# A change to a kernel

A Trainium2 kernel in raw Bass. Each change is traced through the code before it is run; then its result is given, and at the end why.

## The inputs

From the reference program:

~~~python
kernel_name = 'mk_audio_tower_d1_tok_audfeat512_r4_9bf9b0'
~~~

The reference program's inputs, by name, type and shape:

~~~text
x: float32 [32, 256, 64]
L0_tok_kernel: float32 [9, 64, 128]
L0_tok_bias: float32 [128]
L0_attn_in_proj_w: float32 [128, 644]
L0_attn_conv_w: float32 [384, 1, 4]
L0_attn_conv_b: float32 [384]
L0_attn_dt_bias: float32 [4]
L0_attn_A_log: float32 [4]
L0_attn_D_skip: float32 [4]
L0_attn_norm_w: float32 [256]
L0_attn_out_proj_w: float32 [256, 128]
L0_ffn_ln_in_g: float32 [128]
L0_ffn_ln_in_b: float32 [128]
L0_ffn_router_w: float32 [128, 16]
L0_ffn_router_b: float32 [16]
L0_ffn_ew1: float32 [16, 128, 512]
L0_ffn_eb1: float32 [16, 512]
L0_ffn_ew2: float32 [16, 512, 128]
L0_ffn_eb2: float32 [16, 128]
L0_ffn_sw1: float32 [128, 256]
L0_ffn_sb1: float32 [256]
L0_ffn_sw2: float32 [256, 128]
L0_ffn_sb2: float32 [128]
L0_ffn_ff_ln_g: float32 [128]
L0_ffn_ff_ln_b: float32 [128]
L0_ffn_ff_w1: float32 [128, 512]
L0_ffn_ff_b1: float32 [512]
L0_ffn_ff_w2: float32 [512, 128]
L0_ffn_ff_b2: float32 [128]
~~~

## The kernel

This version passes the check below. Parts that the changes do not touch are left out, as marked.

~~~python
import concourse.bass as bass
from concourse import mybir
from collections import namedtuple
from contextlib import ExitStack
Unit = namedtuple("Unit", "u n q")
def skewed(eng, body, units, turns=2):
    def unit(i, c):
        return Unit(turns * i + c, i + c // turns, c % turns)
    body(unit(0, 0), None, None)
    body(unit(0, 1), unit(0, 0), None)
    for c in range(turns):
        body(unit(0, c + 2), unit(0, c + 1), unit(0, c))
# ... lines 13 to 20 left out
def streamed(eng, step, units, turns=2):
    def unit(i, c):
        return Unit(turns * i + c, i + c // turns, c % turns)
    for c in range(turns):
        step(unit(0, c))
    with eng.Fori(1, units // turns) as i:
        for c in range(turns):
            step(unit(i, c))
    for c in range(units // turns * turns, units):
        step(unit(0, c))
# ... lines 31 to 51 left out
def audio_tower(nc, x2, tok_kernel, tok_bias, in_proj, conv_w, conv_b, dt_bias, A_log, D_skip, norm_w,
# ... lines 53 to 59 left out
    AX = mybir.AxisListType
    ds = bass.ds
    SEQS, LIN, CIN, TAPS = 32, 256, 64, 9
    L = LIN - TAPS + 1
    F = 128
    CH = L // 2
    UNITS = SEQS // 2
    NCH = 2 * SEQS
    UT = 2 * L
    NH, HD, NS = 4, 64, 64
# ... lines 70 to 72 left out
    E, DH, DSH = 16, 512, 256
    NF = DH // 128
# ... lines 75 to 78 left out
    T = SEQS * L
    BLK = 128
    NBLK = (2 * T) // BLK + E
    NBLK += NBLK % 2
    SLOTS = NBLK * BLK
    CB = E + 1
    NO_ROW = float(1 << 20)
    EXP1 = 2.718281828459045
    x_slots = nc.dram_tensor("x_slots", (SLOTS, F + 1), fp32, kind="Internal").ap()
    y_tokens = nc.dram_tensor("y_tokens", (CH * 2 * NCH, F), fp32, kind="Internal").ap()
    ctx = ExitStack()
    with ctx:
        def sb(name, shape, dt=fp32):
            return ctx.enter_context(nc.sbuf_tensor(name, shape, dt))
        def sem(name):
            return ctx.enter_context(nc.semaphore(name))
        ident = sb("ident", [128, 128])
        ones_col = sb("ones_col", [128, 1])
        minus_half = sb("minus_half", [128, 64])
# ... lines 98 to 110 left out
        lng = sb("lng", [128, 1])
        lnb = sb("lnb", [128, 1])
        rw = sb("rw", [128, E])
        rb = sb("rb", [CH, E])
        w_s1 = sb("w_s1", [128, DSH])
        b_s1 = sb("b_s1", [128, 2])
        w_s2 = sb("w_s2", [128, 2, F])
        w_e2b = sb("w_e2b", [CB, F])
        fg = sb("fg", [128, 1])
        fbb = sb("fbb", [128, 1])
        w_f1 = sb("w_f1", [128, DH])
        b_f1 = sb("b_f1", [128, NF])
        w_f2 = sb("w_f2", [128, NF, F])
        b_e1 = sb("b_e1", [128, E * NF])
# ... lines 125 to 127 left out
        COMB = sb("COMB", [CH, NCH * CB])
        VAL = sb("VAL", [CH, 2, NCH])
        IDX = sb("IDX", [128, NCH, 2], i32)
        idx_st = [sb(f"idx_st{q}", [128, 8], i32) for q in range(2)]
        EOFF = sb("EOFF", [1, NBLK], i32)
        cumP = sb("cumP", [128, E])
        block_no = sb("block_no", [1, NBLK])
# ... lines 135 to 139 left out
        b_f2 = sb("b_f2", [CH, F])
        Hb = sb("Hb", [CH, NCH * F])
        ARENA = 36600
        arena = sb("arena", [128, ARENA])
        pos = [0]
        def take(parts, *shape):
            n = 1
            for k in shape:
                n *= k
            v = arena[0:parts, pos[0]:pos[0] + n]
            pos[0] += n
            assert pos[0] <= ARENA, pos[0]
            if len(shape) == 2:
                v = v.rearrange("p (a b) -> p a b", b=shape[1])
            if len(shape) == 3:
                v = v.rearrange("p (a b c) -> p a b c", b=shape[1], c=shape[2])
            return v
        pos[0] = 0
        x_all = take(128, 2 * SEQS, CIN)
        x_sq = take(128, 2 * SEQS, CIN)
        sq = take(128, 2 * SEQS)
# ... lines 161 to 171 stand in the diff
        pos[0] = 0
        xin = [take(128, 4, 128) for _ in range(2)]
        xT = take(128, 4 * 128)
        v_s = take(CH, 4 * F)
        v_t = take(CH, 4 * F)
# ... lines 177 to 209 left out
        ee2 = take(CH, 16)
        pos[0] = max(pos[0], 14800)
        diag2 = take(CH, 2, L)
        tokw = take(128, 5, F)
        w_in = take(F, 644)
# ... lines 215 to 220 stand in the diff
        MOE = HHT[0:CH, :]
        after_phase_a = pos[0]
        EW = DH + NF
        w1 = take(128, E * EW)
        w2 = take(128, E * EW)
        staging_at = pos[0]
        pos[0] = after_phase_a
        LG = take(CH, NCH * E)
        r12 = take(CH, NCH)
        r1p = take(CH, NCH)
        nmr = take(CH, NCH)
# ... lines 232 to 237 stand in the diff
        mask = take(CH, NCH * E // 2).bitcast(bf16)
        sml_blocks = take(1, NBLK)
        assert pos[0] <= staging_at
        pos[0] = staging_at
        x_st = [take(128, 4, 2, F + 1) for _ in range(2)]
        comb_st = take(CH, 4, CB)
        combT = take(CB, UT)
        SH = take(128, 2, UT)
        pos[0] = staging_at
        pos[0] = 0
# ... lines 248 to 254 left out
        pos[0] = 0
# ... lines 256 to 262 left out
        pos[0] = staging_at
        outb = [take(CH, 4 * F) for _ in range(2)]
        rest2 = take(CH, 4 * F)
        psum = ctx.enter_context(nc.psum_tensor("psum", [128, 8, 512], fp32))
        chain_count = {}
        def link(eng, counter, ins):
# ... lines 269 to 279 stand in the diff
        dve_step = sem("dve_step")
        pool_turns = sem("pool_turns")
        bands_ready = sem("bands_ready")
        squares_ready = sem("squares_ready")
        row_squares_ready = sem("row_squares_ready")
        windows_ready = sem("windows_ready")
        wsq_ready = sem("wsq_ready")
        wnorm_ready = sem("wnorm_ready")
        a_ready = sem("a_ready")
        def rows(v, parts):
            return v.rearrange("(a n) -> a n", a=1).partition_broadcast(parts) if len(v.shape) == 1 else v
# ... lines 291 to 297 stand in the diff
                sp.dma_start(tokb[:, :], rows(tok_bias, CH)).then_inc(ld_tok, 16)
                for dst, src in ((w_in, in_proj), (cw, rows(conv_w, 128)), (cb[:, :], conv_b),
                                 (dtb[:, :], rows(dt_bias, CH)), (a_log[:, :], rows(A_log, CH)),
                                 (d_col[0:64, :], rows(D_skip[0:4:2], 64)),
                                 (d_col[64:128, :], rows(D_skip[1:4:2], 64)), (nw[:, :], norm_w),
# ... lines 303 to 329 stand in the diff
                nc.gpsimd.memset(IDX[:, :, :], 1 << 20)
                nc.gpsimd.memset(COMB[:, :], 0.25)
                nc.gpsimd.memset(ones_sq[:, :], 1.0)
                nc.gpsimd.memset(band, 1.0)
# ... lines 334 to 336 left out
                link(pool, pool_step, nc.gpsimd.iota(iota_i, pattern=[[-1, E]], base=E, channel_multiplier=0))
# ... lines 338 to 355 left out
                                                       pattern=[[1, CH]], channel_multiplier=-1)
                last.then_inc(bands_ready, 1)
                nc.gpsimd.affine_select(out=diag2[:, :, 0:CH], in_=diag2[:, :, 0:CH],
                                        compare_op=ALU.not_equal, fill=1.0, base=0,
# ... lines 360 to 367 stand in the diff
                for j in range(3, -1, -1):
# ... lines 369 to 376 stand in the diff
                pe.wait_ge(bands_ready, 1)
                pe.wait_ge(ld_tok, 48)
                sqv = sq.rearrange("p (b j) -> p j b", j=2)
                for c in range(2):
                    for j in range(2):
                        last = nc.tensor.matmul(psum[0:CH, 0, c * SEQS:(c + 1) * SEQS],
                                                band[:, 2 * j + c, :], sqv[:, j, :],
                                                start=(j == 0), stop=(j == 1))
                last.then_inc(windows_ready, 1)
            @block.vector
            def _(dve):
                nc.vector.memset(hnT[0], 0.0)
                nc.vector.memset(keep[:, :], 1.0)
# ... lines 390 to 405 stand in the diff
                                        0.0, None, ALU.max).then_inc(wsq_ready, 1)
                dve.wait_ge(wnorm_ready, 1)
                nc.vector.tensor_scalar(wmix, wnorm, 1.0, None, ALU.is_lt)
                link(dve, dve_step, nc.vector.tensor_scalar(small, wnorm, TOK_EPS, None, ALU.add))
                link(dve, dve_step, nc.vector.reciprocal(wsq, small))
                link(dve, dve_step, nc.vector.tensor_scalar(small, wmix, -1.0, 1.0, ALU.mult, ALU.add))
                link(dve, dve_step, nc.vector.tensor_tensor(wsq, wsq, small, ALU.mult))
                link(dve, dve_step, nc.vector.tensor_tensor(wsq, wsq, wmix, ALU.add))
# ... lines 414 to 419 left out
        s = {n: sem("a_" + n) for n in names.split()}
        S = namedtuple("S", s)(**s)
        x_in = (S.x_in0, S.x_in1)
        def stepper(eng, counter):
# ... lines 424 to 426 left out
            def step(ins):
                at[0] = at[0] + 1
                ins.then_inc(counter, 1)
                eng.wait_ge(counter, at[0])
            return begin, step
        bank_of = (2, 3, 2, 2, 3)
        with nc.Block() as block:
            x2t = x2.rearrange("(n p) c -> p n c", p=128)
            @block.sync
            def _(sp):
# ... lines 437 to 443 stand in the diff
                    pe.wait_ge(x_in[a.q], 16 * (a.n + 1))
                    later(pe, S.hnT_ready, a.u)
                    for j in range(4):
                        last = nc.tensor.transpose(psum[:, 0, j * 128:(j + 1) * 128], xin[a.q][:, j, :],
# ... lines 448 to 528 left out
                def mix(c, b):
# ... lines 530 to 533 left out
                    else:
                        pe.wait_ge(S.t_ready, w)
# ... lines 536 to 576 left out
            def _(act):
                def x_copy(a):
                    act.wait_ge(S.xT_psum, a.u + 1)
                    later(act, S.conv_done, a.u)
                    nc.scalar.activation(xT, psum[:, 0, :], ACT.Copy).then_inc(S.xT_ready, 1)
# ... lines 582 to 585 left out
                def relu(a):
                    act.wait_ge(S.biased, a.u + 1)
                    nc.scalar.activation(Hb[:, ds(4 * F * a.u, 4 * F)], v_b, ACT.Relu).then_inc(S.h_ready, 1)
                def hnT_copy(a):
                    act.wait_ge(S.hnT_psum, a.u + 1)
                    later(act, S.ip_ready, 5 * (a.u - 1))
                    nc.scalar.activation(hnT[a.q][:, :, PADL:],
                                         psum[:, 0, 0:UT].rearrange("p (b t) -> p b t", b=2),
                                         ACT.Copy).then_inc(S.hnT_ready, 1)
# ... lines 595 to 608 left out
                def square(c, b):
# ... lines 610 to 612 left out
                    nc.scalar.activation(Sq[:, :, b * L:(b + 1) * L], Yg[:, :, b * L:(b + 1) * L],
                                         ACT.Square).then_inc(S.sq_ready, 1)
# ... lines 615 to 626 left out
            def _(pool):
# ... lines 628 to 635 left out
                def exp_of(b):
                    pool.wait_ge(S.nab_ready, b.u + 1)
                    nc.gpsimd.tensor_tensor(ee, euler[0:CH, :], nab, ALU.pow).then_inc(S.exp_ready, 1)
# ... lines 639 to 648 left out
                def gate(c, b):
                    pool.wait_ge(S.t_ready, 2 * c.u + b + 1)
# ... lines 651 to 656 left out
                def rr_of(c):
                    pool.wait_ge(S.ms_ready, c.u + 1)
                    nc.gpsimd.tensor_tensor(rr, ms, minus_half[0:CH, 0:4], ALU.pow).then_inc(S.rr_ready, 1)
# ... lines 660 to 674 left out
            def _(dve):
# ... lines 676 to 701 left out
                def dt_first(b):
                    dve.wait_ge(S.pd_ready, b.u + 1)
                    ins = nc.vector.tensor_tensor(uu.rearrange("p (j h) -> p j h", h=NH),
                                                  psum[0:CH, 3, :].rearrange("p (j n) -> p j n", n=128)[:, :, 124:128],
                                                  dtb[:, :].unsqueeze(1).broadcast_to([CH, 4, NH]), ALU.add)
                    ins.then_inc(S.dtu_ready, 1)
# ... lines 708 to 711 left out
                def dt_rest(b):
                    dve.wait_ge(S.exp_ready, b.u + 1)
# ... lines 714 to 718 left out
                    src, dst = pa, pb
                    for k in (13, 11, 9, 7, 5, 3):
                        own(nc.vector.scalar_tensor_tensor(dst, src, 1.0 / k, s2, ALU.add, ALU.mult))
                        src, dst = dst, src
# ... lines 723 to 747 left out
                def decayed_scores(c, b):
# ... lines 749 to 754 left out
                    nc.vector.tensor_tensor(M1, L1, psum[0:CH, 4, L:L + CH].unsqueeze(1)
                                            .broadcast_to([CH, NH, CH]), ALU.mult).then_inc(S.m_ready, 1)
                def skip_add(c, b):
# ... lines 758 to 765 left out
                    last.then_inc(S.t_ready, 1)
                def residual(c):
# ... lines 768 to 772 left out
                    for j in range(4):
                        row = Hb[:, ds(4 * F * c.u + j * F, F)]
# ... lines 775 to 788 left out
                def body(a, b, c):
# ... lines 790 to 803 left out
                    if c:
                        residual(c)
                        own_begin((a.u + 1 if a else UNITS) + 13 * (b.u + 1 if b else UNITS) + 2 * c.u)
                        new_stats(c)
                skewed(dve, body, UNITS)
        names = ("var_ready r1_ready t_ready r2_ready xnr_ready xnr_used xT_psum hhT_ready hhT_copied "
                 "lg_psum lg_ready dve_own based")
        B = namedtuple("B", names)(*[sem("b_" + n) for n in names.split()])
# ... lines 812 to 832 stand in the diff
                    later(dve, B.xT_psum, a.u - 1)
                    for j in range(4):
                        last = nc.vector.tensor_scalar(xnr[a.q][:, j, :], Hb[:, ds(4 * F * a.u + j * F, F)],
                                                       MV[:, ds(4 * a.u + j, 1), 0], r12[:, ds(4 * a.u + j, 1)],
                                                       ALU.subtract, ALU.mult)
                    last.then_inc(B.xnr_ready, 1)
                def affine(b):
                    dve.wait_ge(B.xT_psum, b.u + 1)
                    later(dve, B.hhT_copied, b.u - 1)
                    later(dve, B.lg_psum, b.u - 1)
                    nc.vector.tensor_scalar(hhT[b.q], psum[:, b.q, 0:UT], lng[:, 0:1], lnb[:, 0:1], ALU.mult,
                                            ALU.add).then_inc(B.hhT_ready, 1)
                def logits(c):
                    dve.wait_ge(B.lg_psum, c.u + 1)
                    nc.vector.tensor_tensor(LG[:, ds(4 * E * c.u, 4 * E)].rearrange("p (j e) -> p j e", e=E),
                                            psum[0:CH, 2 + c.q, 0:4 * E].rearrange("p (j e) -> p j e", e=E),
                                            rb[:, :].unsqueeze(1).broadcast_to([CH, 4, E]),
                                            ALU.add).then_inc(B.lg_ready, 1)
                def body(a, b, c):
                    if a: normed(a)
                    if b: affine(b)
                    if c: logits(c)
# ... lines 855 to 866 stand in the diff
                                                 bias=nmr[:, ds(4 * a.u + j, 1)])
                    if b:
                        act.wait_ge(B.hhT_ready, b.u + 1)
                        nc.scalar.activation(HHT[:, ds(512 * b.u, UT)], hhT[b.q], ACT.Copy)\
                            .then_inc(B.hhT_copied, 1)
                skewed(act, body, UNITS)
            @block.tensor
            def _(pe):
                def body(a, b, c):
                    if b:
                        pe.wait_ge(B.xnr_ready, b.u + 1)
                        later(pe, B.hhT_ready, b.u - 1)
                        for j in range(4):
                            last = nc.tensor.transpose(psum[:, b.q, j * CH:(j + 1) * CH], xnr[b.q][:, j, :],
                                                       ident[0:CH, 0:CH])
                        last.then_inc(B.xT_psum, 1)
                    if c:
                        pe.wait_ge(B.hhT_ready, c.u + 1)
                        later(pe, B.lg_ready, c.u - 1)
                        for j in range(4):
                            last = nc.tensor.matmul(psum[0:CH, 2 + c.q, j * E:(j + 1) * E],
                                                    hhT[c.q][:, j * CH:(j + 1) * CH], rw[:, :],
                                                    start=True, stop=True)
                        last.then_inc(B.lg_psum, 1)
                skewed(pe, body, UNITS)
        names = ("diff_ready exp_ready mask_ready ranks_ready pool_own lg2_ready")
        R = namedtuple("R", names)(*[sem("r_" + n) for n in names.split()])
        with nc.Block() as block:
            ge = lambda v: v.rearrange("p (g e) -> p g e", e=E)
            Dg, Ex, Key, Oh1, Lg2, Oh2, Wk, TE, CUM = [ge(v[0:CH, :]) for v in big]
# ... lines 897 to 899 left out
            over_e = lambda v: v.unsqueeze(2).broadcast_to([CH, NCH, E])
            each_g = lambda v: v.unsqueeze(1).broadcast_to([CH, NCH, E])
            m1, k1, m2, rs, e1, e2 = row
            @block.scalar
            def _(act):
                act.wait_ge(R.diff_ready, 1)
                nc.scalar.activation(Ex, Dg, ACT.Exp, scale=1.0 / TEMP).then_inc(R.exp_ready, 1)
            @block.tensor
            def _(pe):
                pe.wait_ge(R.mask_ready, 1)
                for k in range(2):
                    nc.tensor.matmul(psum[0:CH, k, :], tri[:, :], mask[:, k * 512:(k + 1) * 512],
                                     start=True, stop=True)
                    last = nc.tensor.matmul(psum[:, 2 + k, :], ones_sq[:, :], mask[:, k * 512:(k + 1) * 512],
                                            start=True, stop=True)
                last.then_inc(R.ranks_ready, 1)
            @block.vector
            def _(dve):
                def step(ins):
                    link(dve, dve_step, ins)
                V = nc.vector
                step(V.tensor_reduce(m1, LGg, AX.X, ALU.max))
                V.tensor_tensor(Dg, LGg, over_e(m1), ALU.subtract).then_inc(R.diff_ready, 1)
                step(V.tensor_tensor(Key, LGg, over_e(m1), ALU.is_equal))
                step(V.tensor_tensor(Key, Key, each_g(rev_iota[0:CH, :]), ALU.mult))
                step(V.tensor_reduce(k1, Key, AX.X, ALU.max))
                step(V.tensor_tensor(Oh1, each_g(rev_iota[0:CH, :]), over_e(k1), ALU.is_equal))
                step(V.scalar_tensor_tensor(Lg2, Oh1, -3.0e38, LGg, ALU.mult, ALU.add))
                step(V.tensor_reduce(m2, Lg2, AX.X, ALU.max))
                step(V.tensor_tensor(Key, Lg2, over_e(m2), ALU.is_equal))
                step(V.tensor_tensor(Key, Key, each_g(rev_iota[0:CH, :]), ALU.mult))
# ... lines 931 to 948 stand in the diff
                prev, cnt, blocks, t0, t1, base = sml[0:6]
                ends = CUMe[:, :, NCH - 1]
                step(V.memset(prev, 0.0))
                step(V.tensor_copy(prev[:, 1:E], ends[:, 0:E - 1]))
# ... lines 953 to 958 left out
                step(V.scalar_tensor_tensor(base, t0, float(BLK), prev, ALU.mult, ALU.subtract))
                step(V.tensor_tensor(CUMe, CUMe, TEe, ALU.subtract))
                step(V.tensor_tensor(CUMe, CUMe, base.unsqueeze(2).broadcast_to([128, E, NCH]), ALU.add))
                step(V.tensor_tensor(Lg2, psum[0:CH, 0:2, :].rearrange("p k (g e) -> p (k g) e", e=E),
                                     CUMe[0:CH].rearrange("p e g -> p g e"), ALU.add))
                step(V.tensor_tensor(Wk, Oh1, Lg2, ALU.mult))
                step(V.tensor_reduce(m1, Wk, AX.X, ALU.add))
                V.tensor_copy(IDX[0:CH, :, 0], m1)
# ... lines 967 to 987 stand in the diff
                    sp.dma_start(w2[:, e * EW:e * EW + DH].rearrange("p (c d) -> p c d", d=F),
                                 ew2[e].rearrange("(c p) d -> p c d", p=128)).then_inc(C.wload, 16)
                sp.wait_ge(C.wload, 16 * (E + 1))
# ... lines 991 to 998 stand in the diff
                    nc.gpsimd.memset(x_st[q].rearrange("p j k f -> p (j k f)"), 0.0)\
                        .then_inc(staged[q], 1)
                last_slot = pool.to_reg(SLOTS - 1)
                def scatter(u):
                    pool.wait_ge(staged[u.q], u.n + 2)
                    pool.sem_inc(pool_turns)
# ... lines 1005 to 1012 left out
                for q in range(2):
                    pool.wait_ge(scattered[q], 16 * 8 * (UNITS // 2))
            @block.scalar
            def _(act):
                def stage(u):
                    if not isinstance(u.n, int) or u.n > 0:
                        act.wait_ge(scattered[u.q], 128 * u.n)
                    if isinstance(u.n, int) and u.n == 0:
                        act.wait_ge(staged[u.q], 1)
                        act.wait_ge(C.ids_ready, 1)
# ... lines 1023 to 1031 left out
                def body(a, b, c):
                    if a: stage(a)
                    if b:
                        act.wait_ge(C.up_psum, b.u + 1)
# ... lines 1036 to 1039 left out
                        last.then_inc(C.up_used, 1)
                skewed(act, body, UNITS)
            @block.tensor
            def _(pe):
                def body(a, b, c):
                    if b:
# ... lines 1046 to 1049 left out
                        last.then_inc(C.up_psum, 1)
                        pe.wait_ge(C.comb_ready, b.u + 1)
# ... lines 1052 to 1055 left out
                        last.then_inc(C.comb_psum, 1)
                        pe.wait_ge(C.up_used, b.u + 1)
                        pe.wait_ge(C.combT_ready, b.u + 1)
                        later(pe, C.moe_ready, b.u)
                        for j in range(4):
                            o = psum[0:CH, 3, j * F:(j + 1) * F]
                            t = slice(j * CH, (j + 1) * CH)
                            for k in range(2):
                                nc.tensor.matmul(o, SH[:, k, t], w_s2[:, k, :], start=(k == 0), stop=False)
                            last = nc.tensor.matmul(o, combT[:, t], w_e2b[:, :], start=False, stop=True)
                        last.then_inc(C.down_psum, 1)
# ... lines 1067 to 1072 stand in the diff
                        nc.vector.tensor_copy(comb_st.rearrange("p j e -> p (j e)"),
                                              COMB[:, ds(4 * CB * b.u, 4 * CB)]).then_inc(C.comb_ready, 1)
                        dve.wait_ge(C.comb_psum, b.u + 1)
                        later(dve, C.down_psum, b.u)
                        nc.vector.tensor_copy(combT, psum[0:CB, 2, 0:UT]).then_inc(C.combT_ready, 1)
                    if c:
                        dve.wait_ge(C.down_psum, c.u + 1)
                        nc.vector.tensor_copy(MOE[:, ds(512 * c.u, 512)], psum[0:CH, 3, :])\
                            .then_inc(C.moe_ready, 1)
                skewed(dve, body, UNITS)
        names = ("xb0 xb1 xb2 xb3 xT_psum hT_ready w1_ready up_psum eh_ready down_psum yo_ready "
                 "row_ready yst0 yst1 yst2 yst3")
        X = namedtuple("X", names)(*[sem("x_" + n) for n in names.split()])
        x_here = (X.xb0, X.xb1, X.xb2, X.xb3)
        y_stored = (X.yst0, X.yst1, X.yst2, X.yst3)
        with nc.Block() as block:
            @block.sync
            def _(sp):
                def load(t):
                    later(sp, X.xT_psum, t.u - 3)
                    later(sp, X.row_ready, t.u - 3)
                    sp.dma_start(xb[t.q], x_slots[ds(BLK * t.u, BLK), :]).then_inc(x_here[t.q], 16)
                streamed(sp, load, NBLK, 4)
            @block.tensor
            def _(pe):
                def body(a, b, c):
                    if b:
                        pe.wait_ge(X.w1_ready, b.u + 1)
                        pe.wait_ge(X.hT_ready, b.u + 1)
# ... lines 1102 to 1106 left out
                        last.then_inc(X.up_psum, 1)
                    if a:
                        pe.wait_ge(x_here[a.q], 16 * (a.n + 1))
                        later(pe, X.hT_ready, a.u - 1)
                        nc.tensor.transpose(psum[:, a.q % 2, 0:BLK], xb[a.q][:, 0:F], ident[:, :])\
                            .then_inc(X.xT_psum, 1)
                    if c:
                        at = pe.value_load(EOFF[0:1, ds(c.u, 1)], min_val=0, max_val=(E - 1) * EW)
                        pe.wait_ge(X.eh_ready, c.u + 1)
# ... lines 1116 to 1121 left out
                        last.then_inc(X.down_psum, 1)
                skewed(pe, body, NBLK, 4)
            @block.scalar
            def _(act):
                def body(a, b, c):
                    if b:
                        act.wait_ge(X.up_psum, b.u + 1)
                        later(act, X.down_psum, b.u - 1)
                        for k in range(NF):
                            last = nc.scalar.activation(EHT[b.q % 2][:, k * 128:(k + 1) * 128],
                                                        psum[:, 2 + b.q % 2, k * 128:(k + 1) * 128],
                                                        ACT.Silu, bias=w1_blk[b.q][:, DH + k:DH + k + 1])
                        last.then_inc(X.eh_ready, 1)
                    if c:
                        act.wait_ge(X.down_psum, c.u + 1)
                        later(act, y_stored[c.q], 16 * c.n)
                        nc.scalar.activation(YO[c.q], psum[:, 4 + c.q % 2, 0:F], ACT.Copy)\
                            .then_inc(X.yo_ready, 1)
                skewed(act, body, NBLK, 4)
            @block.gpsimd
            def _(pool):
                last_row = pool.to_reg(CH * 2 * NCH - 1)
                def scatter(t):
                    pool.wait_ge(X.row_ready, t.u + 1)
                    pool.sem_inc(pool_turns)
                    pool.wait_ge(X.yo_ready, t.u + 1)
                    pool.sem_inc(pool_turns)
                    nc.gpsimd.indirect_dma_start(
                        out=y_tokens, out_offset=bass.IndirectOffsetOnAxis(ap=y_row[t.q], axis=0),
                        in_=YO[t.q], in_offset=None, bounds_check=last_row, oob_is_err=False)\
                        .then_inc(y_stored[t.q], 16)
                streamed(pool, scatter, NBLK, 4)
                for q in range(4):
                    pool.wait_ge(y_stored[q], 16 * (NBLK // 4))
            @block.vector
            def _(dve):
                def prepare(t):
                    at = dve.value_load(EOFF[0:1, ds(t.u, 1)], min_val=0, max_val=(E - 1) * EW)
                    later(dve, X.eh_ready, t.u - 3)
                    nc.vector.tensor_copy(w1_blk[t.q], w1[:, ds(at, EW)]).then_inc(X.w1_ready, 1)
                    dve.wait_ge(X.xT_psum, t.u + 1)
                    later(dve, X.up_psum, t.u - 1)
                    nc.vector.tensor_scalar(hT[t.q % 2], psum[:, t.q % 2, 0:BLK], lng[:, 0:1],
                                            lnb[:, 0:1], ALU.mult, ALU.add).then_inc(X.hT_ready, 1)
                    later(dve, y_stored[t.q], 16 * t.n)
                    nc.vector.tensor_copy(y_row[t.q], xb[t.q][:, F:F + 1]).then_inc(X.row_ready, 1)
                streamed(dve, prepare, NBLK, 4)
        names = ("y0 y1 h_ready mixed ve_ready rs_ready fh_ready fhT_psum fhT_ready "
                 "up_psum up_used down_psum rest_ready out_ready st0 st1 own dve_own")
        D = namedtuple("D", names)(*[sem("d_" + n) for n in names.split()])
        y_here = (D.y0, D.y1)
        stored = (D.st0, D.st1)
        with nc.Block() as block:
            outv = out.rearrange("(g p) f -> p g f", p=CH)
            @block.sync
            def _(sp):
                yv = y_tokens.rearrange("(p r) f -> p r f", p=CH)
                def load(u):
                    later(sp, D.mixed, u.u - 1)
                    for p0, p1 in ((0, 112), (112, CH)):
                        sp.dma_start(GY[u.q][p0:p1, :, :], yv[p0:p1, ds(8 * u.u, 8), :])\
                          .then_inc(y_here[u.q], 16)
                def store(u):
                    sp.wait_ge(D.out_ready, u.u + 1)
                    for p0, p1 in ((0, 112), (112, CH)):
                        sp.dma_start(outv[p0:p1, ds(4 * u.u, 4), :],
                                     outb[u.q][p0:p1, :].rearrange("p (j f) -> p j f", f=F))\
                          .then_inc(stored[u.q], 16)
                ahead(sp, load, store, UNITS, 3)
                for q in range(2):
                    sp.wait_ge(stored[q], 32 * (UNITS // 2))
            @block.gpsimd
            def _(pool):
                own_begin, own = stepper(pool, D.own)
                def body(a, b, c):
                    if a:
                        pool.wait_ge(D.ve_ready, a.u + 1)
                        nc.gpsimd.tensor_tensor(rs3[:, :], ve3[:, :], minus_half[0:CH, 0:4], ALU.pow)\
                            .then_inc(D.rs_ready, 1)
                    if b:
                        pool.wait_ge(D.mixed, b.u + 1)
                        pool.wait_ge(D.h_ready, b.u + 1)
                        later(pool, D.out_ready, b.u)
                        own_begin(b.u)
                        own(nc.gpsimd.tensor_tensor(rest2, h_st, mo[b.q].rearrange("p j f -> p (j f)"), ALU.add))
                        nc.gpsimd.tensor_tensor(rest.rearrange("p (j f) -> p j f", f=F),
                                                rest2.rearrange("p (j f) -> p j f", f=F),
                                                b_f2[:, :].unsqueeze(1).broadcast_to([CH, 4, F]), ALU.add)\
                            .then_inc(D.rest_ready, 1)
                skewed(pool, body, UNITS)
            @block.vector
            def _(dve):
# ... lines 1214 to 1249 left out
                def final(c):
                    dve.wait_ge(D.down_psum, c.u + 1)
# ... lines 1252 to 1264 left out
            def _(pe):
                def body(a, b, c):
# ... lines 1267 to 1273 left out
                    if c:
# ... lines 1275 to 1281 left out
                        last.then_inc(D.down_psum, 1)
# ... lines 1283 to 1289 left out
            def _(act):
                def body(a, b, c):
                    if b:
                        later(act, D.rest_ready, b.u)
                        nc.scalar.activation(h_st, Hb[:, ds(4 * F * b.u, 4 * F)], ACT.Copy)\
                            .then_inc(D.h_ready, 1)
                        for k in range(NF):
                            act.wait_ge(D.up_psum, 4 * b.u + k + 1)
                            if k == 0:
                                later(act, D.down_psum, b.u)
                            nc.scalar.activation(FH[:, k, :], psum[:, 1 + k, 0:UT], ACT.Silu,
                                                 bias=b_f1[:, k:k + 1]).then_inc(D.up_used, 1)
                skewed(act, body, UNITS)
# ... lines 1303 to 1333 left out
~~~

## The check

Each version is built for the chip and then run in the instruction-level simulator with its race detector on. The run must end, and the outputs must be finite and agree with the reference within bounds. A version can fail by a data race, a semaphore race, a deadlock, NaN or inf, wrong values, a read of memory that it has not written, or a refusal by the build. The simulator fills memory that was never written with NaN and refuses most reads of bytes that still belong to an earlier tile.

## Change 1, to the kernel above

~~~diff
--- before.py
+++ after.py
@@ -161,11 +161,9 @@
         wsq = take(CH, NCH)
         wnorm = take(CH, NCH)
         small = take(CH, NCH)
-        plus_half = take(CH, NCH)
         wmix = take(CH, NCH)
         band = take(128, 4, CH)
         cw = take(128, 384 * KC)
-        zero_src = take(128, 10, F + 1)
         iota_i = take(128, E).bitcast(i32)
         iota_b = take(1, NBLK).bitcast(i32)
         assert pos[0] <= 14800
@@ -215,6 +213,7 @@
         w_tap = take(F, KC, 384)
         w_out = take(128, 2, F)
         hnT = [take(128, 2, L + PADL) for _ in range(2)]
+        zero_src = take(128, 10, F + 1)
         pos[0] = 0
         XNR = take(CH, NCH * F)
         HHT = take(128, UNITS * 512)
@@ -232,6 +231,7 @@
         v64 = [take(CH, NCH) for _ in range(4)]
         xnr = [take(CH, 4, F) for _ in range(2)]
         hhT = [take(128, UT) for _ in range(2)]
+        big_at = pos[0]
         big = [take(128, NCH * E) for _ in range(9)]
         sml = [take(128, E) for _ in range(8)]
         row = [take(CH, NCH) for _ in range(6)]
@@ -269,11 +269,11 @@
             chain_count[counter.name] = chain_count.get(counter.name, 0) + 1
             ins.then_inc(counter, 1)
             eng.wait_ge(counter, chain_count[counter.name])
-        ld_x = sem("ld_x")
+        XPARTS = 4
+        ld_x = [sem(f"ld_x{n}") for n in range(XPARTS)]
         ld_tok = sem("ld_tok")
         ld_ssm = sem("ld_ssm")
         ld_ffn = sem("ld_ffn")
-        ld_experts = sem("ld_experts")
         zeros_ready = sem("zeros_ready")
         slots_zeroed = sem("slots_zeroed")
         pool_step = sem("pool_step")
@@ -291,7 +291,10 @@
         with nc.Block() as block:
             @block.sync
             def _(sp):
-                sp.dma_start(x_all, x2[:, 0:CIN].rearrange("(n p) c -> p n c", p=128)).then_inc(ld_x, 16)
+                for n in range(XPARTS):
+                    g = slice(n * NCH // XPARTS, (n + 1) * NCH // XPARTS)
+                    sp.dma_start(x_all[:, g, :], x2[:, 0:CIN].rearrange("(n p) c -> p n c", p=128)[:, g, :])\
+                        .then_inc(ld_x[n], 16)
                 kw = tok_kernel.rearrange("k c f -> c k f")
                 sp.dma_start(tokw[0:64, 0:5, :], kw[:, 0:TAPS:2, :]).then_inc(ld_tok, 16)
                 sp.dma_start(tokw[64:128, 0:4, :], kw[:, 1:TAPS:2, :]).then_inc(ld_tok, 16)
@@ -303,27 +306,11 @@
                                  (w_out, out_proj.rearrange("(c p) f -> p c f", p=128))):
                     with nc.allow_non_contiguous_dma(reason="small vectors"):
                         sp.dma_start(dst, src).then_inc(ld_ssm, 16)
-                for dst, src in ((lng[:, :], ln_g), (lnb[:, :], ln_b), (rw[:, :], router_w),
-                                 (rb[:, :], rows(router_b, CH)), (w_s1[:, :], sw1), (b_s1[:, :], sb1),
-                                 (w_s2[:, :, :], sw2.rearrange("(c p) f -> p c f", p=128)),
-                                 (w_e2b[0:E, :], eb2), (w_e2b[E:CB, :], rows(sb2, 1)), (fg[:, :], ffg),
-                                 (fbb[:, :], ffb), (w_f1[:, :], fw1), (b_f1[:, :], fb1),
-                                 (w_f2[:, :, :], fw2.rearrange("(c p) f -> p c f", p=128)),
-                                 (b_f2[:, :], rows(fb2, CH)), (b_e1[:, :], eb1)):
-                    with nc.allow_non_contiguous_dma(reason="small vectors"):
-                        sp.dma_start(dst, src).then_inc(ld_ffn, 16)
-                sp.wait_ge(zeros_ready, 2)
-                zr = x_slots.rearrange("(n p) f -> p n f", p=128)
-                for n in range(0, NBLK, 10):
-                    sp.dma_start(zr[:, n:n + 10, :], zero_src)\
-                      .then_inc(slots_zeroed, 16)
-                sp.wait_ge(slots_zeroed, 16 * (NBLK // 10))
             @block.gpsimd
             def _(pool):
                 nc.gpsimd.memset(zero_src[:, :, 0:F], 0.0).then_inc(zeros_ready, 1)
                 nc.gpsimd.memset(zero_src[:, :, F:F + 1], NO_ROW).then_inc(zeros_ready, 1)
                 nc.gpsimd.memset(minus_half[:, :], -0.5)
-                nc.gpsimd.memset(plus_half, 0.5)
                 nc.gpsimd.memset(euler[:, :], EXP1)
                 nc.gpsimd.memset(eps_row[:, :], EPS)
                 nc.gpsimd.memset(ones_col[:, :], 1.0)
@@ -360,8 +347,6 @@
                                         pattern=[[0, 2], [-1, CH]], channel_multiplier=1)
                 nc.gpsimd.affine_select(out=tri[:, :], in_=tri[:, :], compare_op=ALU.is_ge, fill=1.0,
                                         base=0, pattern=[[-1, CH]], channel_multiplier=1)
-                pool.wait_ge(ld_x, 16)
-                nc.gpsimd.tensor_tensor(x_sq, x_all, x_all, ALU.mult).then_inc(squares_ready, 1)
                 pool.wait_ge(ld_ssm, 16 * 9)
                 link(pool, pool_step, nc.gpsimd.tensor_tensor(a_neg[:, 0, :], euler[0:CH, 0:NH], a_log[:, :],
                                                               ALU.pow))
@@ -369,8 +354,14 @@
                     last = nc.gpsimd.tensor_scalar(a_neg[:, j, :], a_neg[:, 0, :], -1.0, 0.0,
                                                    ALU.mult, ALU.add)
                 last.then_inc(a_ready, 1)
-                pool.wait_ge(wsq_ready, 1)
-                nc.gpsimd.tensor_tensor(wnorm, wsq, plus_half, ALU.pow).then_inc(wnorm_ready, 1)
+            @block.scalar
+            def _(act):
+                for n in range(XPARTS):
+                    g = slice(n * NCH // XPARTS, (n + 1) * NCH // XPARTS)
+                    act.wait_ge(ld_x[n], 16)
+                    nc.scalar.activation(x_sq[:, g, :], x_all[:, g, :], ACT.Square).then_inc(squares_ready, 1)
+                act.wait_ge(wsq_ready, 1)
+                nc.scalar.activation(wnorm, wsq, ACT.Sqrt).then_inc(wnorm_ready, 1)
             @block.tensor
             def _(pe):
                 pe.wait_ge(row_squares_ready, 1)
@@ -390,16 +381,17 @@
                 link(dve, dve_step, nc.vector.memset(wait_carrier[:, :], 0.0))
                 nc.vector.memset(keep[0:1, :].rearrange("p (b c h) -> p b c h", b=2, c=2)[:, :, 0, :], 0.0)
                 nc.vector.memset(hnT[1], 0.0)
-                dve.wait_ge(squares_ready, 1)
-                nc.vector.tensor_reduce(sq, x_sq, AX.X, ALU.add).then_inc(row_squares_ready, 1)
+                for n in range(XPARTS):
+                    g = slice(n * NCH // XPARTS, (n + 1) * NCH // XPARTS)
+                    dve.wait_ge(squares_ready, n + 1)
+                    last = nc.vector.tensor_reduce(sq[:, g], x_sq[:, g, :], AX.X, ALU.add)
+                last.then_inc(row_squares_ready, 1)
                 dve.wait_ge(ld_ssm, 16 * 9)
                 cwv = cw.rearrange("p (c k) -> p k c", k=KC)
                 for k in range(KC):
                     nc.vector.tensor_tensor(w_tap[:, k, :], w_in[:, DI:DI + 384], cwv[:, k, :], ALU.mult)
                 for c in range(2):
                     nc.vector.tensor_scalar(w_out[:, c, :], w_out[:, c, :], nw[:, c:c + 1], None, ALU.mult)
-                dve.wait_ge(ld_ffn, 16 * 16)
-                nc.vector.tensor_scalar(w_s2[:, :, :], w_s2[:, :, :], 0.25, None, ALU.mult)
                 dve.wait_ge(windows_ready, 1)
                 nc.vector.tensor_scalar(wsq.rearrange("p (b c) -> p c b", c=2),
                                         psum[0:CH, 0, 0:NCH].rearrange("p (c b) -> p c b", c=2),
@@ -437,7 +429,26 @@
                 def load(u):
                     later(sp, S.xT_psum, u.u - 1)
                     sp.dma_start(xin[u.q], x2t[:, ds(4 * u.u, 4), :]).then_inc(x_in[u.q], 16)
-                streamed(sp, load, UNITS)
+                zr = x_slots.rearrange("(n p) f -> p n f", p=128)
+                fills = NBLK // 10
+                def load_and_fill(u):
+                    load(u)
+                    sp.dma_start(zr[:, ds(10 * u.u, 10), :], zero_src).then_inc(slots_zeroed, 16)
+                sp.wait_ge(zeros_ready, 2)
+                streamed(sp, load_and_fill, fills)
+                for u in range(fills, UNITS):
+                    load(Unit(u, u // 2, u % 2))
+                for dst, src in ((lng[:, :], ln_g), (lnb[:, :], ln_b), (rw[:, :], router_w),
+                                 (rb[:, :], rows(router_b, CH)), (w_s1[:, :], sw1), (b_s1[:, :], sb1),
+                                 (w_s2[:, :, :], sw2.rearrange("(c p) f -> p c f", p=128)),
+                                 (w_e2b[0:E, :], eb2), (w_e2b[E:CB, :], rows(sb2, 1)), (fg[:, :], ffg),
+                                 (fbb[:, :], ffb), (w_f1[:, :], fw1), (b_f1[:, :], fb1),
+                                 (w_f2[:, :, :], fw2.rearrange("(c p) f -> p c f", p=128)),
+                                 (b_f2[:, :], rows(fb2, CH)), (b_e1[:, :], eb1)):
+                    with nc.allow_non_contiguous_dma(reason="small vectors"):
+                        sp.dma_start(dst, src).then_inc(ld_ffn, 16)
+                sp.wait_ge(ld_ffn, 16 * 16)
+                sp.wait_ge(slots_zeroed, 16 * fills)
             @block.tensor
             def _(pe):
                 def x_transposes(a):
@@ -812,21 +823,28 @@
         with nc.Block() as block:
             @block.gpsimd
             def _(pool):
-                pool.wait_ge(B.var_ready, 1)
-                nc.gpsimd.tensor_tensor(v64[1], v64[0], minus_half[0:CH, :], ALU.pow).then_inc(B.r1_ready, 1)
-                pool.wait_ge(B.t_ready, 1)
-                nc.gpsimd.tensor_tensor(v64[3], v64[2], minus_half[0:CH, :], ALU.pow).then_inc(B.r2_ready, 1)
+                def keep_rows(u):
+                    pool.wait_ge(B.xnr_ready, u.u + 1)
+                    pool.sem_inc(pool_turns)
+                    rows_of = xnr[u.q].rearrange("p j f -> p (j f)")
+                    nc.gpsimd.tensor_tensor(XNR[:, ds(4 * F * u.u, 4 * F)], rows_of,
+                                            ones_col[0:CH, :].broadcast_to([CH, 4 * F]), ALU.mult)\
+                        .then_inc(B.xnr_used, 1)
+                streamed(pool, keep_rows, UNITS)
             @block.vector
             def _(dve):
                 mean, var = MV[:, :, 0], MV[:, :, 1]
                 nc.vector.tensor_scalar(v64[0], var, EPS, None, ALU.add).then_inc(B.var_ready, 1)
                 dve.wait_ge(B.r1_ready, 1)
+                link(dve, dve_step, nc.vector.reciprocal(v64[1], v64[1]))
                 link(dve, dve_step, nc.vector.tensor_tensor(v64[2], var, v64[1], ALU.mult))
                 link(dve, dve_step, nc.vector.tensor_tensor(v64[2], v64[2], v64[1], ALU.mult))
                 nc.vector.tensor_scalar(v64[2], v64[2], EPS, None, ALU.add).then_inc(B.t_ready, 1)
+                nc.vector.tensor_scalar(w_s2[:, :, :], w_s2[:, :, :], 0.25, None, ALU.mult)
                 nc.vector.tensor_scalar(r1p, v64[1], 1.0, None, ALU.add)
                 nc.vector.scalar_tensor_tensor(nmr, mean, -1.0, v64[1], ALU.mult, ALU.mult)
                 dve.wait_ge(B.r2_ready, 1)
+                link(dve, dve_step, nc.vector.reciprocal(v64[3], v64[3]))
                 link(dve, dve_step, nc.vector.tensor_tensor(r12, v64[1], v64[3], ALU.mult))
                 def normed(a):
                     later(dve, B.xnr_used, a.u - 1)
@@ -855,12 +873,13 @@
                 skewed(dve, body, UNITS)
             @block.scalar
             def _(act):
+                act.wait_ge(B.var_ready, 1)
+                nc.scalar.activation(v64[1], v64[0], ACT.Sqrt).then_inc(B.r1_ready, 1)
+                act.wait_ge(B.t_ready, 1)
+                nc.scalar.activation(v64[3], v64[2], ACT.Sqrt).then_inc(B.r2_ready, 1)
                 def body(a, b, c):
                     if a:
                         act.wait_ge(B.xnr_ready, a.u + 1)
-                        nc.scalar.activation(XNR[:, ds(4 * F * a.u, 4 * F)],
-                                             xnr[a.q].rearrange("p j f -> p (j f)"), ACT.Copy)\
-                            .then_inc(B.xnr_used, 1)
                         for j in range(4):
                             h = Hb[:, ds(4 * F * a.u + j * F, F)]
                             nc.scalar.activation(h, h, ACT.Identity, scale=r1p[:, ds(4 * a.u + j, 1)],
@@ -931,18 +950,6 @@
                 step(V.tensor_reduce(k1, Key, AX.X, ALU.max))
                 step(V.tensor_tensor(Oh2, each_g(rev_iota[0:CH, :]), over_e(k1), ALU.is_equal))
                 V.tensor_tensor(ge(mask), Oh1, Oh2, ALU.add).then_inc(R.mask_ready, 1)
-                dve.wait_ge(R.exp_ready, 1)
-                step(V.tensor_reduce(rs, Ex, AX.X, ALU.add))
-                step(V.reciprocal(rs, rs))
-                step(V.tensor_tensor(Wk, Oh1, Ex, ALU.mult))
-                step(V.tensor_reduce(e1, Wk, AX.X, ALU.add))
-                step(V.tensor_tensor(VAL[:, 0, :], e1, rs, ALU.mult))
-                step(V.tensor_tensor(Wk, Oh2, Ex, ALU.mult))
-                step(V.tensor_reduce(e2, Wk, AX.X, ALU.add))
-                step(V.tensor_tensor(VAL[:, 1, :], e2, rs, ALU.mult))
-                step(V.tensor_tensor(Wk, Oh1, over_e(VAL[:, 0, :]), ALU.mult))
-                step(V.tensor_tensor(Key, Oh2, over_e(VAL[:, 1, :]), ALU.mult))
-                V.tensor_tensor(COMB[:, :].rearrange("p (g e) -> p g e", e=CB)[:, :, 0:E], Wk, Key, ALU.add)
                 dve.wait_ge(R.ranks_ready, 1)
                 step(V.tensor_copy(TEe, psum[:, 2:4, :].rearrange("p k (g e) -> p e (k g)", e=E)))
                 step(V.tensor_tensor_scan(big[8], big[7], big[7], 0.0, ALU.add, ALU.max))
@@ -967,21 +974,15 @@
                 step(V.tensor_tensor(Key, Oh2, Lg2, ALU.mult))
                 step(V.tensor_reduce(m2, Key, AX.X, ALU.add))
                 V.tensor_copy(IDX[0:CH, :, 1], m2)
-                blkE = arena[0:1, staging_at:staging_at + NBLK * E].rearrange("p (j e) -> p j e", e=E)
-                blkN = sml_blocks
-                step(V.tensor_tensor(blkE, cumP[0:1, :].unsqueeze(1).broadcast_to([1, NBLK, E]),
-                                     block_no[:, :].unsqueeze(2).broadcast_to([1, NBLK, E]), ALU.is_le))
-                step(V.tensor_reduce(blkN, blkE, AX.X, ALU.add))
-                step(V.tensor_scalar(blkN, blkN, float(E - 1), float(EW), ALU.min, ALU.mult))
-                V.tensor_copy(EOFF[:, :], blkN)
         names = ("st_ready0 st_ready1 scat0 scat1 wload up_psum up_used comb_ready comb_psum combT_ready "
-                 "down_psum moe_ready ids_ready")
+                 "down_psum moe_ready ids_ready experts_known")
         C = namedtuple("C", names)(*[sem("c_" + n) for n in names.split()])
         scattered = (C.scat0, C.scat1)
         staged = (C.st_ready0, C.st_ready1)
         with nc.Block() as block:
             @block.sync
             def _(sp):
+                sp.wait_ge(C.experts_known, 1)
                 sp.dma_start(w1.rearrange("p (e h) -> p e h", e=E)[:, :, 0:DH],
                              ew1.rearrange("e d h -> d e h")).then_inc(C.wload, 16)
                 for e in range(E):
@@ -991,8 +992,6 @@
             @block.gpsimd
             def _(pool):
                 assert 2 * NCH <= F
-                nc.gpsimd.tensor_copy(w1.rearrange("p (e h) -> p e h", e=E)[:, :, DH:EW],
-                                      b_e1[:, :].rearrange("p (e k) -> p e k", e=E))
                 nc.gpsimd.iota(row_ids[:, 0:2 * NCH], pattern=[[1, 2 * NCH]], base=0,
                                channel_multiplier=2 * NCH).then_inc(C.ids_ready, 1)
                 for q in range(2):
@@ -1067,6 +1066,31 @@
                 skewed(pe, body, UNITS)
             @block.vector
             def _(dve):
+                def step(ins):
+                    link(dve, dve_step, ins)
+                V = nc.vector
+                rs, e1, e2 = row[3:6]
+                step(V.tensor_reduce(rs, Ex, AX.X, ALU.add))
+                step(V.reciprocal(rs, rs))
+                step(V.tensor_tensor(Wk, Oh1, Ex, ALU.mult))
+                step(V.tensor_reduce(e1, Wk, AX.X, ALU.add))
+                step(V.tensor_tensor(VAL[:, 0, :], e1, rs, ALU.mult))
+                step(V.tensor_tensor(Wk, Oh2, Ex, ALU.mult))
+                step(V.tensor_reduce(e2, Wk, AX.X, ALU.add))
+                step(V.tensor_tensor(VAL[:, 1, :], e2, rs, ALU.mult))
+                step(V.tensor_tensor(Wk, Oh1, over_e(VAL[:, 0, :]), ALU.mult))
+                step(V.tensor_tensor(Key, Oh2, over_e(VAL[:, 1, :]), ALU.mult))
+                V.tensor_tensor(COMB[:, :].rearrange("p (g e) -> p g e", e=CB)[:, :, 0:E], Wk, Key, ALU.add)
+                blkE = arena[0:1, big_at:big_at + NBLK * E].rearrange("p (j e) -> p j e", e=E)
+                blkN = sml_blocks
+                step(V.tensor_tensor(blkE, cumP[0:1, :].unsqueeze(1).broadcast_to([1, NBLK, E]),
+                                     block_no[:, :].unsqueeze(2).broadcast_to([1, NBLK, E]), ALU.is_le))
+                step(V.tensor_reduce(blkN, blkE, AX.X, ALU.add))
+                step(V.tensor_scalar(blkN, blkN, float(E - 1), float(EW), ALU.min, ALU.mult))
+                step(V.tensor_copy(EOFF[:, :], blkN))
+                nc.vector.tensor_copy(w1.rearrange("p (e h) -> p e h", e=E)[:, :, DH:EW],
+                                      b_e1[:, :].rearrange("p (e k) -> p e k", e=E))\
+                    .then_inc(C.experts_known, 1)
                 def body(a, b, c):
                     if b:
                         later(dve, C.comb_psum, b.u)
~~~

### Trace

1. The hunks, in order.
 - Arena: `plus_half` goes; `zero_src` moves from the prologue scratch to after `hnT`; `big_at` is recorded before `big`.
 - Semaphores: `ld_x` becomes four, `ld_experts` goes, `experts_known` is added.
 - Prologue SP: `x_all` loads in four parts; the 16 ffn loads and the slot fills leave.
 - Prologue Pool: the squaring and the `pow` for `wnorm` go. ACT gains four `Square` pieces and a `Sqrt`.
 - Prologue DVE: four row reductions; the `w_s2` scaling leaves.
 - Phase A SP: loads and fills interleave, then the ffn loads and two waits.
 - Phase B: Pool copies `xnr` to `XNR`; ACT does two `Sqrt`; DVE adds two reciprocals and the `w_s2` scaling.
 - Routing block: the gate weights (`VAL`, `COMB`) and `EOFF` leave for DVE of block C, which also takes over the bias columns of `w1`; SP waits on `experts_known`.

2. Arena sums. `zero_src` sits at `max(pos[0], 14800)` + `diag2` 496 + `tokw` 640 + `w_in` 644 + `w_tap` + `w_out` 256 + `hnT`. The constants KC and PADL are in lines left out, but the sizes are a few thousand elements, far from 36600. Does a phase A buffer overlap it? Phase A scratch ends by `pos[0] = max(pos[0], 14800)`, and what follows is allocated in sequence, so `zero_src` outlives the prologue scratch. `XNR` and `HHT` (0 to 16384) are first written in phase B, and SP ends phase A with `sp.wait_ge(slots_zeroed, 16 * fills)`. Closed, whatever it overlaps above.

3. Four-part load. NCH = 64, slices 0:16, 16:32, 32:48, 48:64, each with its own semaphore, so no two DMAs share a count, which is what the Trainium skill's DMA page asks for. ACT waits `ld_x[n]` at 16, squares into `x_sq[:, g, :]` and increments; DVE waits 1, 2, 3, 4. ACT is a strict FIFO, so count n+1 means piece n is done. `last.then_inc(row_squares_ready, 1)` fires on the fourth reduction, behind three earlier ones in DVE order. PE then reads the whole of `sq`.

4. `wnorm`. DVE writes `wsq` with `ALU.max` against 0 and increments `wsq_ready`; ACT takes `Sqrt` and increments `wnorm_ready`; DVE waits on that before it overwrites `wsq`. Can the input be negative? The `max` closes that. `plus_half` has no printed reader left.

5. Phase A SP. NBLK = 2·7936/128 + 16 = 124 + 16 = 140, `fills` = 14. `streamed(sp, load_and_fill, 14)` runs u = 0, 1 in Python, `Fori(1, 7)` gives u = 2 to 13, and there is no remainder. Then u = 14 (n 7, q 0) and u = 15 (n 7, q 1), the same n and q as the loop would give. The fills cover blocks 0:10 up to 130:140, all 140. All fourteen share one semaphore, but only the total 224 is waited for. `zeros_ready` reached 2 by the two Pool memsets. The load of u=2 waits `xT_psum` ≥ 1, so `xin[0]` has been read. A stall? PE waits only on `x_in`, and the fills wait on nothing.

6. The ffn weights. Sixteen tuples, `ld_ffn` waited for at 256 at the end of phase A. First printed readers are `lng`, `lnb`, `rw`, `rb` in phase B. `w_s2` is scaled in phase B once, by DVE, and read by PE in block C. `b_e1` is read in block C. A phase A read in left-out lines cannot be excluded but none of these names belongs to it. `w_s2` is still scaled exactly once.

7. Phase B statistics. DVE writes `v64[0]`, ACT gives sqrt in `v64[1]`, `r1_ready`; DVE takes the reciprocal in place under `link`, so v64[1] = 1/sqrt(var+EPS), the same value as the power -0.5. `v64[2]` goes out with `t_ready`, `v64[3]` returns, is inverted under `link`, and `r12` is linked. `r1p` and `nmr` precede `xnr_ready` in DVE order, and ACT reads them after `xnr_ready`. The waits are acyclic: ACT finishes both roots before its loop.

8. Phase B Pool. Unit u waits `xnr_ready` ≥ u+1, multiplies by `ones_col[0:CH, :]` broadcast to [124-row CH, 512] and increments `xnr_used` once. CH = 248/2 = 124. DVE overwriting `xnr[0]` at u=2 waits `xnr_used` ≥ 1 and `xT_psum` ≥ 1. At u=15 it waits 14 of each. Pool makes 16 increments. All operands are SBUF, legal for GpSimd. ACT no longer reads `xnr`. `ones_col` is set to 1.0 in the prologue, so the product is a copy.

9. Routing block after the removal. Does anything overwrite `Ex`, `Oh1`, `Oh2` before block C? Order in `big`: Dg 0, Ex 1, Key 2, Oh1 3, Lg2 4, Oh2 5, Wk 6, TE 7, CUM 8. Of `big`, the remaining steps write TE, CUM, `Lg2`, `Wk`, `Key`; none touches Dg, Ex, Oh1 or Oh2. `exp_ready` loses its waiter, so ACT's write of `Ex` is separated from its reader by the end of the block. That is the same boundary that hands the unlinked `IDX` copy to the next block's ACT. Its implementation is not printed. `row[3:6]` matches the old `rs, e1, e2`.

10. Block C memory. `after_phase_a` = 16384; LG 1024, three rows 192, `v64` 256, `xnr` 1024, `hhT` 992, so `big_at` = 16384 + 3488 = 19872. `big` 9216, `sml` 128, `row` 384, `mask` 512, `sml_blocks` 140 end at 30252, under `staging_at` = 32896. All of it is inside `w1` (16384:24640) and `w2` (24640:32896). Could SP overwrite `Ex` or `Oh1` while DVE reads them? `sp.wait_ge(C.experts_known, 1)` stands before the first weight DMA, and the increment is on the last DVE preparation instruction. `blkE` takes 19872:22112, away from `x_st` at 32896, which Pool memsets at the same time; the old place would have collided.

11. `blkE` covers big[0], big[1] and 64·3 = 192 columns of big[2], which is `Key`. The `COMB` add reads `Key` and is not linked; the next DVE instruction writes `blkE` over those columns on partition 0. Is this a hazard? It is a write after a read on one engine. The Trainium skill calls DVE a strict FIFO and states that the next op does not start until the pipe empties, while it warns about read after write and says an op not held may start earlier. The later writer cannot feed the earlier reader unless it overtakes its input stream, which an in-order datapath does not do. `Ex` in big[1] was last read by linked steps. The detector's view of an unlinked same-engine pair of this kind is not settled by a printed line.

12. The bias copy writes columns 512:516 of each 516 in `w1`, crossing LG, `r12`, `xnr`, `hhT` and big[0] to big[4]. It follows `step(V.tensor_copy(EOFF...))`, so `blkE` has been reduced and every earlier reader has finished. The `w1` DMA covers 0:512 of each row, disjoint. `EOFF` is first read in the next block. `COMB` is read into `comb_st` after four linked steps.

13. Progress in block C. DVE's preparation waits only on its own `dve_step`, whose Python count continues across blocks. Pool needs ACT and `ids_ready`, ACT needs Pool, PE needs DVE's `comb_ready` later; SP's weight loads end at 16·17 = 272 with 17 DMAs. No cycle. Semaphores grow by 3 net.

14. Weighing. Every moved producer keeps an ordered path to its reader, and the counts agree at first, middle and last trips. The riskiest new access is `blkE` over `Key` just after the unlinked `COMB` read; the in-order DVE closes it for the data. The heavier reuse, the weight DMA over the routing arrays, is closed by `sp.wait_ge(C.experts_known, 1)`. The forecast is a pass, with a data race report at step 11 as the main alternative.

Verdict before the run: it passes the check (chance of passing: 77 in 100).

### Result

The version failed with a data race.

~~~text
RaceCondition: Single-core race (core 0)
WRITE(arena) without proper synchronization with prior op READ(arena) which is DVE instruction #1245, but this WRITE is only synchronized with DVE instructions through #1244.
Prior Instruction I-3593 : DVE TensorTensor wait:S[dve_step]>=51 out=[dt.float32@COMB_set:[[1088, 124], [17, 64], [1, 16]]] in=[dt.float32@arena_set+26016:[[36600, 124], [1, 1024]], dt.float32@arena_set+21920:[[36600, 124], [1, 1024]]] op=AluOpType.add 
Current Instruction I-3594 : DVE TensorTensor out=[dt.float32@arena_set+19872:[[36600, 1], [1, 2240]]] in=[dt.float32@cumP_set:[[16, 1], [0, 140], [1, 16]], dt.float32@block_no_set:[[140, 1], [1, 140], [0, 16]]] op=AluOpType.is_le  update:S[dve_step]++1
~~~

## Why change 1 failed

Another version passed the same check. Against the failing version:

~~~diff
--- before.py
+++ after.py
@@ -1080,7 +1080,7 @@
                 step(V.tensor_tensor(VAL[:, 1, :], e2, rs, ALU.mult))
                 step(V.tensor_tensor(Wk, Oh1, over_e(VAL[:, 0, :]), ALU.mult))
                 step(V.tensor_tensor(Key, Oh2, over_e(VAL[:, 1, :]), ALU.mult))
-                V.tensor_tensor(COMB[:, :].rearrange("p (g e) -> p g e", e=CB)[:, :, 0:E], Wk, Key, ALU.add)
+                step(V.tensor_tensor(COMB[:, :].rearrange("p (g e) -> p g e", e=CB)[:, :, 0:E], Wk, Key, ALU.add))
                 blkE = arena[0:1, big_at:big_at + NBLK * E].rearrange("p (j e) -> p j e", e=E)
                 blkN = sml_blocks
                 step(V.tensor_tensor(blkE, cumP[0:1, :].unsqueeze(1).broadcast_to([1, NBLK, E]),
~~~

The `COMB` add reads `Key` and carries no increment: `V.tensor_tensor(COMB[:, :]..., Wk, Key, ALU.add)`. The next DVE instruction writes `blkE`, which starts at `big_at` = 19872 and is 140·16 = 2240 long, so it ends at 22112. `Key` is `big[2]`, at 19872 + 2·1024 = 21920, the second input printed for I-3593. On partition 0 the last 192 columns of `blkE` fall on `Key`. The rule comes from the message: even between two DVE compute instructions, a write over bytes that the prior one reads needs a wait or an explicit drain that covers that reader. DVE had waited only through #1244, and the reader is #1245.

The repair wraps the add in `step(...)`, so it increments `dve_step` and DVE waits for it before I-3594. That is a real completion wait.

On a chip harm is unlikely (not run). The Trainium skill gives DVE a strict FIFO queue, and its DVE page one streaming pipeline; that page's measured same-engine failures are reads after writes. `blkE` reaches column 21920 only after 2048 of its own elements, while the add reads 1024 in all. The harmlessness is inferred.

In the kernel before change 1, `blkE` lay at `staging_at`, apart from `big`, and `dve.wait_ge(R.ranks_ready, 1)` with linked steps came between the two.

The trace in hindsight. Step 11 found the exact pair, the 192 columns and the missing link, then closed it: "an in-order datapath does not do". It answered whether data would be damaged, while the check asks whether a semaphore orders the two accesses. It left the detector's view as "not settled by a printed line" and step 14 still forecast a pass. The code gave strong signs: nearly every dependent DVE pair in the routing steps goes through `link`, whose `eng.wait_ge(counter, ...)` waits on DVE's own counter, and the unlinked `COMB` add had just been placed directly before a write over its input. Step 11 also leaned on the pipe emptying before the next op, although the same page says that an op not held starts earlier; by its model I-3594, with inputs and output all from partition 0, is probably not held. The other recounted sums stand: `big_at` 19872, the end at 30252, `staging_at` 32896, 140 blocks and 14 fills. Two side remarks misstate waits, without bearing on the result. Step 5 says that PE waits only on `x_in`, but the printed code also has `later(pe, S.hnT_ready, a.u)`, and the fills follow `sp.wait_ge(zeros_ready, 2)` and the waits in `load`. Step 13 says that Pool needs `ids_ready`, but Pool's `iota` raises it and the printed waiter is ACT. Step 12's bias copy is safe because four linked steps separate it from the add.

To carry over. When scratch is moved onto a region that other values still use, list the last reader of each overlapped value and confirm that a wait or an explicit drain orders it before the first write, even when reader and writer are neighbours on DVE.
